# A change to a kernel

A Trainium2 kernel in raw Bass. Each change is traced through the code before it is run; then its result is given, and at the end why.

## The inputs

From the reference program:

~~~python
kernel_name = 'mk_gnn_ffn_d2_gnn_r8_8fb75c'
~~~

The reference program's inputs, by name, type and shape:

~~~text
x: float32 [1250, 512]
src: int32 [20000]
dst: int32 [20000]
edge_weight: float32 [20000]
L0_gnn_eps: float32 []
L0_gnn_W1: float32 [512, 1024]
L0_gnn_b1: float32 [1024]
L0_gnn_g1: float32 [1024]
L0_gnn_be1: float32 [1024]
L0_gnn_W2: float32 [1024, 512]
L0_gnn_b2: float32 [512]
L0_gnn_g2: float32 [512]
L0_gnn_be2: float32 [512]
L0_ffn_gate_w: float32 [1, 512, 8]
L0_ffn_experts: float32 [8, 512, 512]
L1_gnn_weight: float32 [512, 512]
L1_ffn_rw: float32 [7, 512]
L1_ffn_rb: float32 [7]
L1_ffn_w1: float32 [8, 512, 2048]
L1_ffn_b1: float32 [8, 2048]
L1_ffn_w2: float32 [8, 2048, 512]
L1_ffn_b2: float32 [8, 512]
~~~

## The kernel

This version passes the check below. Parts that the changes do not touch are left out, as marked.

~~~python
from contextlib import ExitStack
import numpy as np
import concourse.bass as bass
from concourse import mybir
F32 = mybir.dt.float32
F32R = mybir.dt.float32r
F16 = mybir.dt.float16
BF16 = mybir.dt.bfloat16
I32 = mybir.dt.int32
ACT = mybir.ActivationFunctionType
ALU = mybir.AluOpType
X = mybir.AxisListType.X
N = 1250
D = 512
TR = 125
NT = N // TR
EVEN_ROWS = 112
KD = D // 128
# ... lines 19 to 23 left out
SET = 3
# ... lines 25 to 39 left out
PLACES = 160
NP = NE * PLACES
CH = PLACES // 2
NG = NP // 128
# ... lines 44 to 66 left out
def shape_constants():
    c = np.zeros((128, C_END), np.float32)
# ... lines 69 to 92 left out
    digits = np.zeros((128, DG_END), np.float32)
    tried = np.zeros((128, len(SHIFTS) + 1), np.float32)
    for r, s in enumerate(SHIFTS):
# ... lines 96 to 132 left out
    def wait(self, n=None):
        self.engine.wait_ge(self.semaphore, self.n if n is None else n)
    def then(self, ins):
        n = self.mark(ins)
        self.wait()
        return n
# ... lines 139 to 143 left out
def phase_adjacency(nc, sem, g):
    RING = 3
# ... lines 146 to 165 left out
    E = room("column_onehot", [EB, RING, SET_PAIRS, COLUMNS], F32)
    L = room("low_onehot", [EB, RING, SET_PAIRS, 128], F32)
    LW = room("low_weighted", [EB, RING, SET_PAIRS, 128], F32)
# ... lines 169 to 194 left out
    var = sem("a_var")
    dev = sem("a_dev")
# ... lines 197 to 223 left out
    def bank(n, which):
        return g.psum[:, 2 * (n % RING) + which, 0:SET * COLUMNS]
    def piece(n, which, j):
        return g.psum[:, 2 * (n % RING) + which, j * COLUMNS:(j + 1) * COLUMNS]
# ... lines 228 to 235 left out
    with nc.Block() as block:
        @block.sync
        def _(sp):
# ... lines 239 to 246 left out
            for i in range(0, NT, 2):
                sp.dma_start(g.x_rows[0:EVEN_ROWS, i:i + 2, :], x_tiles[0:EVEN_ROWS, i:i + 2, :]).then_inc(g.x_loaded, 16)
            sp.dma_start(g.x_rows[EVEN_ROWS:TR, :, :], x_tiles[EVEN_ROWS:TR, :, :]).then_inc(g.x_loaded, 16)
        @block.vector
        def _(v):
            s = g.steps.on(v)
            s.mark(v.memset(g.zeros[:, :], 0.0))
# ... lines 254 to 256 left out
            s.then(v.tensor_scalar(win_i[:, :], raw_i[:, 1, :], float(WIN_MUL), 0.0, ALU.mult, ALU.add))
# ... lines 258 to 262 left out
            for a in range(4):
                at.spread = s.mark(v.tensor_scalar(spread[:, a, :], g.ones[0:EQ, 0:NW], extent[:, a:a + 1], None,
                                                   ALU.mult))
            v.wait_ge(src_loaded, 16)
            s.then(v.tensor_scalar(scaled_i[:, :], raw_i[:, 0, :], float(SRC_MUL), float(16 << SRC_SHIFT),
                                   ALU.mult, ALU.add))
            s.then(v.tensor_single_scalar(high_i[:, :], scaled_i[:, :], SRC_SHIFT, ALU.logical_shift_right))
            s.mark(v.scalar_tensor_tensor(out=keylow[:, 1, :], in0=high_i[:, :], scalar=-float(TR),
                                          in1=raw_i[:, 0, :], op0=ALU.mult, op1=ALU.add))
            s.then(v.scalar_tensor_tensor(out=part_key[:, :], in0=win_i[:, :], scalar=float(KEY - WIN),
                                          in1=raw_i[:, 1, :], op0=ALU.mult, op1=ALU.add))
            at.keyed = s.mark(v.scalar_tensor_tensor(out=keylow[:, 0, :], in0=high_i[:, :], scalar=float(WIN),
                                                     in1=part_key[:, :], op0=ALU.mult, op1=ALU.add))
# ... lines 276 to 279 left out
            s.then(v.scalar_tensor_tensor(out=meets[:, :], in0=ext[:, 1], scalar=g.rowno[0:NW, :],
                                          in1=meets1[:, :], op0=ALU.is_ge, op1=ALU.mult))
            s.mark(v.scalar_tensor_tensor(out=pick[:, 0, :], in0=meets[:, :], scalar=-256.0,
                                          in1=g.blkno[0:NW, :], op0=ALU.mult, op1=ALU.add))
            s.then(v.tensor_tensor(pick[:, 1, :], meets[:, :], g.blkno[0:NW, :], ALU.mult))
# ... lines 285 to 288 left out
            at.diag = s.mark(v.tensor_scalar(diag[:, :], g.ident[0:NW, 0:NW], lohi[:, 0:1], None, ALU.mult))
# ... lines 290 to 293 left out
            at.chosen = s.mark(v.tensor_tensor(
                chosen[:, :, :, :].rearrange("q h u w -> q (h u) w"),
                g.psum[0:EQ, 2, 0:NW].unsqueeze(1).to_broadcast(shape),
                g.slot_at[0:EQ, :].unsqueeze(2).to_broadcast(shape), ALU.is_equal))
# ... lines 298 to 303 left out
            first = [v.alloc_register(f"v_first{j}") for j in range(SET)]
# ... lines 305 to 311 left out
            for n in range(NSETS):
                pairs = pairs_of(n)
                windows = slice(n * SET, n * SET + pairs // SLOTS)
                if n == 0:
                    v.wait_ge(pair_copied, LOW_COPIED)
                if n >= RING:
                    v.wait_ge(used, n - RING + 1)
                shape = [EB, pairs, 128]
                v.tensor_tensor(L[:, n % RING, 0:pairs], g.lows[0:EB, :].unsqueeze(1).to_broadcast(shape),
                                g.pair_low[:, windows, :].rearrange("p w u -> p (w u)").unsqueeze(2).to_broadcast(shape),
                                ALU.is_equal).then_inc(low_made, 1)
                if n == 0:
                    v.wait_ge(turned, KEY_PICKED)
                    s.then(v.tensor_tensor(g.pair_key[:, :, :].rearrange("p w u -> p u w"),
                                           picked(PICK_KEY).rearrange("p (u w) -> p u w", u=SLOTS),
                                           g.w2k[0:EB, :].unsqueeze(1).to_broadcast([EB, SLOTS, NW]), ALU.subtract))
# ... lines 328 to 330 left out
                v.tensor_tensor(E[:, n % RING, 0:pairs], g.columns[0:EB, :].unsqueeze(1).to_broadcast(shape),
                                g.pair_key[:, windows, :].rearrange("p w u -> p (w u)").unsqueeze(2).to_broadcast(shape),
                                ALU.is_equal).then_inc(column_made, 1)
                v.reg_mov(need, m)
                with v.Fori(0, extra[n % LOAD]) as k:
                    lo = load_first(v, first, n)
# ... lines 337 to 351 left out
                if n in TILE_SET:
# ... lines 353 to 355 left out
                    v.bn_stats(g.stats[:, i, :], g.x_rows[:, i, :]).then_inc(stat, 1)
                if n == DEV_SET - 1:
                    s.mark(v.tensor_scalar(g.eps0[:, :], g.eps0[:, :], 1.0, None, ALU.add))
                    v.wait_ge(stat, NT)
                    for t in range(NT):
                        v.bn_aggr(g.meanvar[:, t, :], g.stats[:, t, :]).then_inc(var, 1)
            v.wait_ge(dev, 1)
            s.then(v.reciprocal(g.rstd[:, :], g.dev[:, :]))
            s.then(v.scalar_tensor_tensor(out=g.shift[:, :], in0=g.meanvar[:, :, 0], scalar=-1.0, in1=g.rstd[:, :],
                                          op0=ALU.mult, op1=ALU.mult))
# ... lines 366 to 368 left out
        def _(t):
            t.sem_inc(more_used, 2)
            t.sem_inc(drained, 2 * RING)
# ... lines 372 to 378 left out
            rows = [keylow[:, 0, :], keylow[:, 1, :], wraw[:, :]]
            for a, of in enumerate(rows):
# ... lines 381 to 392 left out
            for to, of in ((PICK_LOW, rows[1]), (PICK_KEY, rows[0]), (PICK_WEIGHT, rows[2])):
# ... lines 394 to 401 left out
            for n in range(NSETS):
# ... lines 403 to 409 left out
                if n in TILE_SET:
# ... lines 411 to 419 left out
                    for k in range(KD):
                        ins = t.transpose(g.psum[:, 6, k * TR:(k + 1) * TR], g.x_rows[:, i, k * 128:(k + 1) * 128],
# ... lines 422 to 433 left out
                for q in range(pairs):
                    t.matmul(piece(n, 0, q // SLOTS), ones_of(L[:, n % RING, q, :]), ones_of(E[:, n % RING, q, :]),
                             start=q == 0, stop=False, skip_group_check=True)
                by_scalar = (SET_PAIRS - HERE) * n
                for q in range(pairs):
# ... lines 439 to 442 left out
                    ins = t.matmul(piece(n, 1, q // SLOTS), LW[:, n % RING, q, :], E[:, n % RING, q, :],
# ... lines 444 to 455 left out
                for which in range(2):
                    ins = t.matmul(bank(n, which)[:, 0:128], g.zeros[0:EB, :], g.zeros[0:EB, :], start=False, stop=True,
# ... lines 458 to 460 left out
        def _(q):
            q.wait_ge(pair_copied, WEIGHT_COPIED)
            for n in range(NSETS):
                pairs = pairs_of(n)
                q.wait_ge(low_made, n + 1)
                if n >= RING:
                    q.wait_ge(used, n - RING + 1)
                for p in range(pairs - HERE, pairs):
                    w, u = n * SET + p // SLOTS, p % SLOTS
                    q.tensor_scalar(LW[:, n % RING, p, :], L[:, n % RING, p, :], g.pair_w[:, w, u:u + 1], None,
                                    ALU.mult).then_inc(weighted_here, 1)
        @block.scalar
        def _(a):
            def drain(n):
                a.wait_ge(summed, n + 1)
                windows = pairs_of(n) // SLOTS
                columns = slice(n * SET * WIN, (n * SET + windows) * WIN)
# ... lines 478 to 490 left out
            first = [a.alloc_register(f"a_first{j}") for j in range(SET)]
            m = a.alloc_register("more_weighted_blocks")
            a.reg_mov(m, 1)
            for n in range(NSETS):
# ... lines 495 to 498 left out
                if n >= RING:
                    a.wait_ge(used, n - RING + 1)
                for q in range(pairs - HERE):
                    w, u = n * SET + q // SLOTS, q % SLOTS
                    a.activation(LW[:, n % RING, q, :], L[:, n % RING, q, :], ACT.Copy,
                                 scale=g.pair_w[:, w, u:u + 1]).then_inc(weighted, 1)
                with a.Fori(0, extra[n % LOAD]) as k:
                    lo = load_first(a, first, n)
# ... lines 507 to 516 left out
                    a.wait_ge(x_gated, i)
                    a.activation(xT[:, :, :], g.psum[:, 6, 0:KD * TR].rearrange("p (k c) -> p k c", k=KD),
                                 ACT.Copy).then_inc(x_copied, 1)
                if n == DEV_SET:
                    a.wait_ge(var, NT)
                    a.activation(g.dev[:, :], g.meanvar[:, :, 1], ACT.Sqrt, bias=g.eps_col[0:TR, :]).then_inc(dev, 1)
                if n >= 1:
                    drain(n - 1)
            drain(NSETS - 1)
class NormSteps:
    LAG = 2
# ... lines 528 to 547 stand in the diff
        self.base = -NT
    def next_rows(self):
        self.base += NT
        return self
    def after(self, t):
        return self.base + t + 1
def deviation(a, g, sems, t):
    a.wait_ge(sems.var, sems.after(t))
    a.activation(g.dev[:, t:t + 1], g.meanvar[:, t, 1:2], ACT.Sqrt, bias=g.eps_col[0:TR, :]).then_inc(sems.dev, 1)
def norm_rows(a, g, to, t):
    return a.activation(to[:, t, :], g.x_rows[:, t, :], ACT.Identity, bias=g.shift[:, t:t + 1],
                        scale=g.rstd[:, t:t + 1])
def cut_products(t, out, stat, mov, start, stop, again=False):
    t.matmul(out, stat[0], mov[0], start=start, stop=False, skip_group_check=again)
    t.matmul(out, stat[0], mov[1], start=False, stop=False, skip_group_check=again)
    return t.matmul(out, stat[1], mov[0], start=False, stop=stop, skip_group_check=again)
def bn_scale_shift(v, s, g, var, dev, n, mean, var_ap, bias, gamma, beta, scale, shift, scratch):
    v.tensor_scalar(scratch[0], var_ap, EPS, None, ALU.add).then_inc(var, 1)
    s.then(v.tensor_tensor(scratch[1], mean, bias, ALU.add))
    s.then(v.tensor_tensor(scratch[1], bias, scratch[1], ALU.subtract))
    v.wait_ge(dev, n)
    s.then(v.reciprocal(scratch[3], scratch[2]))
    s.then(v.tensor_tensor(scale, scratch[3], gamma, ALU.mult))
    s.then(v.tensor_tensor(scratch[1], scratch[1], scale, ALU.mult))
def phase_gnn0(nc, sem, g):
# ... lines 573 to 576 left out
    R = g.rows_cut
# ... lines 578 to 591 left out
    r_hi = sem("g0_rhi")
    r_lo = sem("g0_rlo")
    residual = sem("g0_residual")
    scaled = sem("g0_scaled")
    normed = sem("g0_normed")
# ... lines 597 to 618 left out
    def r_at(k, part):
        return R[:, NT - 1 - k, part, :]
# ... lines 621 to 626 left out
    def W2_cut(k, part):
        return W2_first[:, k, part, :] if k < 2 else W2_rest[:, k - 2, part, :]
    with nc.Block() as block:
# ... lines 630 to 643 left out
        def _(q):
            for t in range(NT):
                q.wait_ge(normed, t + 1)
                q.tensor_tensor(g.x_rows[:, t, :], g.x_rows[:, t, :], g.xn[:, t, :], ALU.add).then_inc(residual, 1)
# ... lines 648 to 651 left out
            q.tensor_tensor(g.gate_part[:, :, :], by_tile, g.rstd[:, :].unsqueeze(2).to_broadcast(shape),
                            ALU.mult).then_inc(gate_step, 1)
            q.tensor_tensor(g.gate_base[:, :, :], g.shift[:, :].unsqueeze(2).to_broadcast(shape),
                            gate_sum.unsqueeze(1).to_broadcast(shape), ALU.mult).then_inc(gate_step, 1)
# ... lines 656 to 661 left out
        def _(a):
# ... lines 663 to 668 left out
            def drain1(m):
# ... lines 670 to 672 left out
                for b, (lo, hi) in enumerate(BLOCKS):
                    a.activation(g.h1[:, m, lo:hi], g.psum[:, bank1(m, b), 0:hi - lo], ACT.Relu,
                                 bias=bn.shift[:, m:m + 1], scale=bn.scale[:, m:m + 1]).then_inc(m1_drained, 1)
# ... lines 676 to 688 left out
            for i, (b, k) in enumerate(order0):
# ... lines 690 to 692 left out
                if b == 0:
                    norm_rows(a, g, g.xn, k).then_inc(normed, 1)
                    a.wait_ge(normed, k + 1)
                    a.activation(r_at(k, 0), g.xn[:, k, :], ACT.Identity).then_inc(r_hi, 1)
# ... lines 697 to 714 left out
        def _(t):
            for i, (b, k) in enumerate(order0):
# ... lines 717 to 719 left out
                if b == 0:
                    t.wait_ge(r_lo, k + 1)
                t.wait_ge(cut, i + 1)
                for d in range(KD):
                    ps = g.psum[:, bank0(b, d), 0:hi - lo]
                    f = slice(d * 128, (d + 1) * 128)
# ... lines 726 to 737 left out
            for m in range(KH0):
# ... lines 739 to 743 left out
                for b, (lo, hi) in enumerate(BLOCKS):
                    if m == 0 and b == 2:
                        t.wait_ge(lo_cut, 3 * KD)
                    for k in range(KD):
                        ins = cut_products(t, g.psum[:, bank1(m, b), 0:hi - lo],
# ... lines 749 to 751 left out
            for i, (b, k) in enumerate(order2):
# ... lines 753 to 761 left out
                for d in range(KD):
                    f = slice(d * 128, (d + 1) * 128)
                    ins = cut_products(t, g.psum[:, bank2(b, d), 0:hi - lo], (W2_cut(k, 0)[:, f], W2_cut(k, 1)[:, f]),
# ... lines 765 to 767 left out
                if k == KH0 - 1:
                    t.matmul(g.psum[:, bank2(b, 3), 0:2], g.zeros[:, :], g.zeros[:, 0:2], start=False,
                             stop=True, skip_group_check=True).then_inc(m2_summed, 1)
        @block.vector
        def _(v):
# ... lines 773 to 790 left out
            def norm1(m):
                v.wait_ge(m1_summed, m + 1)
                for b, (lo, hi) in enumerate(BLOCKS):
                    s.mark(v.bn_stats(bn.stats[:, b, :], g.psum[:, bank1(m, b), 0:hi - lo]))
                s.wait()
                s.then(v.bn_aggr(bn.mv[:, :], bn.stats[:, 0:3, :]))
                c = slice(m, m + 1)
# ... lines 798 to 800 left out
                v.tensor_tensor(bn.shift[:, c], bn.b[:, c], g.be1v[:, c], ALU.add).then_inc(m1_scaled, 1)
# ... lines 802 to 814 left out
            for t in range(NT):
                v.wait_ge(r_hi, t + 1)
                v.tensor_tensor(r_at(t, 1), g.xn[:, t, :], r_at(t, 0).bitcast(F32), ALU.subtract).then_inc(r_lo, 1)
            for t in range(NT):
                v.wait_ge(r_lo, t + 1)
                v.wait_ge(residual, t + 1)
                v.tensor_scalar(g.xn[:, t, :], g.xn[:, t, :], g.eps0[0:TR, :], None, ALU.mult).then_inc(scaled, 1)
# ... lines 822 to 838 left out
            for b, (lo, hi) in enumerate(BLOCKS):
                for d in range(KD):
                    v.wait_ge(m2_drained, KD * b + d + 1)
                    s.mark(v.bn_stats(bn.stats[:, d * 3 + b, :], g.yT[:, d, lo:hi]))
            s.wait()
            for d in range(KD):
                s.mark(v.bn_aggr(bn.mv4[:, d, :], bn.stats[:, 3 * d:3 * d + 3, :]))
# ... lines 846 to 849 left out
            v.tensor_tensor(bn.shift[:, 0:KD], bn.b[:, 0:KD], g.be2v[:, :], ALU.add).then_inc(m2_scaled, 1)
# ... lines 851 to 856 left out
def project(g):
    def produce(t, i, out):
        c = slice(i * TR, (i + 1) * TR)
        for k in range(KD):
            ins = cut_products(t, out, (g.gthi[:, k, c], g.gtlo[:, k, c]),
# ... lines 862 to 880 left out
        ins = t.transpose(g.psum[0:TR, turn_bank(i) + 1, j * TR:(j + 1) * TR],
                          g.A1T[0:TR, r, (c0 + j) * TR:(c0 + j + 1) * TR], g.ident[0:TR, 0:TR])
# ... lines 883 to 892 left out
def phase_route(nc, sem, g, produce, rows):
# ... lines 894 to 933 left out
    added = sem("c_added")
    stats = g.norm.next_rows()
    normed = sem("c_normed")
# ... lines 937 to 959 left out
    with nc.Block() as block:
        @block.vector
        def _(v):
            s = g.steps.on(v)
            lo, hi = BLOCKS[0]
            for d in range(KD // 2, KD):
                at.scaled = s.mark(v.tensor_scalar(g.yT[:, d, lo:hi], g.yT[:, d, lo:hi], g.bn.scale[:, d:d + 1],
                                                   g.bn.shift[:, d:d + 1], ALU.mult, ALU.add))
# ... lines 968 to 971 left out
            norm = NormSteps(v, s, g, stats)
            for i in range(NT + NormSteps.LAG):
                if i < NT:
                    v.wait_ge(produced, i + 1)
                    v.tensor_tensor(g.x_rows[:, i, :], g.x_rows[:, i, :], g.psum[0:TR, i % 4, :],
                                    ALU.add).then_inc(added, 1)
                    v.wait_ge(added, i + 1)
# ... lines 979 to 983 left out
                norm.step(i)
            def cut_rest(e, i):
                half = slice(i % 2 * 256, (i % 2 + 1) * 256)
# ... lines 987 to 990 left out
            v.wait_ge(stats.ready, stats.after(NT - 1))
            s.wait()
            s.mark(v.tensor_tensor(gates[:, :, :], gates[:, :, :], g.rstd[:, :].unsqueeze(2).to_broadcast(shape),
                                   ALU.mult))
            s.then(v.tensor_tensor(gate_shift[:, :, :], g.shift[:, :].unsqueeze(2).to_broadcast(shape),
                                   g.x_gates[:, NT * NE:(NT + 1) * NE].unsqueeze(1).to_broadcast(shape), ALU.mult))
            s.then(v.tensor_tensor(gates[:, :, :], gates[:, :, :], gate_shift[:, :, :], ALU.add))
            s.then(v.tensor_scalar(plan[:, :, :], gates[:, :, :], FLOOR, None, ALU.max))
            for i in range(SINKHORN):
# ... lines 1000 to 1002 left out
                s.then(v.reciprocal(rcol[:, :], g.psum[0:TR, 6, 0:NE]))
                s.then(v.tensor_tensor(plan[:, :, :], plan[:, :, :], rcol[:, :].unsqueeze(1).to_broadcast([TR, NT, NE]),
                                       ALU.mult))
                s.then(v.tensor_reduce(rowsum[:, :], plan[:, :, :], X, ALU.add))
                s.then(v.reciprocal(rrow[:, :], rowsum[:, :]))
                s.then(v.tensor_tensor(plan[:, :, :], plan[:, :, :], rrow[:, :].unsqueeze(2).to_broadcast([TR, NT, NE]),
                                       ALU.mult))
            at.planned = s.mark(v.tensor_copy(P16[:, :, :, :], plan[:, :, :].unsqueeze(3).to_broadcast(
                [TR, NT, NE, 16])))
            v.wait_ge(moved, SINKHORN + 2)
            for r, shift in enumerate(SHIFTS):
# ... lines 1014 to 1024 left out
                v.tensor_scalar(enough[:, :], count[:, :], g.digits[:, DG_TOP + r:DG_TOP + r + 1], float(2**shift),
                                ALU.is_ge, ALU.mult).then_inc(to_count, 1)
# ... lines 1027 to 1030 left out
            at.threshold = s.mark(v.tensor_scalar(diag[:, :], g.first16[:, :], bits[:, :].bitcast(F32), None, ALU.mult))
            v.wait_ge(back, 1)
            least = g.psum[0:TR, 7, 0:NE].unsqueeze(2).to_broadcast([TR, NE, NT])
# ... lines 1034 to 1038 left out
            def running():
                s.then(v.tensor_tensor_scan(flat(rank[:, :, :]), g.not_first_tile[0:TR, :],
                                            g.psum[0:TR, 6, 0:NE * NT], 0.0, ALU.mult, ALU.add))
# ... lines 1042 to 1044 left out
            s.then(v.tensor_scalar(need[:, :], need[:, :], -1.0, float(TOP), ALU.mult, ALU.add))
            s.then(v.tensor_tensor(rank[:, :, :], rank[:, :, :], need[:, :].unsqueeze(2).to_broadcast([TR, NE, NT]),
                                   ALU.is_le))
            s.then(v.tensor_tensor(rank[:, :, :], rank[:, :, :], equal[:, :, :], ALU.mult))
            s.then(v.tensor_tensor(chosen[:, :, :], above[:, :, :], rank[:, :, :], ALU.add))
            at.active = s.mark(v.scalar_tensor_tensor(out=active[:, :, :], in0=by_expert, scalar=0.5,
                                                      in1=chosen[:, :, :], op0=ALU.is_gt, op1=ALU.mult))
            s.then(v.tensor_reduce(is_out[:, :], chosen[:, :, :].rearrange("p e t -> p t e"), X, ALU.add))
            s.then(v.tensor_scalar(is_out[:, :], is_out[:, :], 1.0, None, ALU.add))
            s.then(v.reciprocal(is_out[:, :], is_out[:, :]))
            v.wait_ge(back, 3)
            running()
            s.then(v.tensor_tensor(rank[:, :, :], rank[:, :, :],
                                   g.place0[0:TR, :].unsqueeze(2).to_broadcast([TR, NE, NT]), ALU.add))
            s.then(v.tensor_tensor(rank[:, :, :], rank[:, :, :], active[:, :, :], ALU.mult))
# ... lines 1060 to 1066 left out
            s.then(v.tensor_tensor(hot_group[:, :, :], digits[:, 1, :].unsqueeze(2).to_broadcast([TR, NT, NG]),
                                   tables16[0:TR, C_G - C_Q:C_TOKEN - C_Q].unsqueeze(1).to_broadcast([TR, NT, NG]),
                                   ALU.is_equal))
            numbers = tables[0:TR, C_TOKEN - C_Q:].rearrange("p (t a) -> p t a", a=2)
            s.mark(v.tensor_tensor(token_part[:, :, :, :], hot_group[:, :, :].unsqueeze(3).to_broadcast([TR, NT, NG, 2]),
                                   numbers.unsqueeze(2).to_broadcast([TR, NT, NG, 2]), ALU.mult))
            at.hot = s.mark(v.tensor_tensor(hot_place[:, :, :], digits[:, 0, :].unsqueeze(2).to_broadcast([TR, NT, 128]),
                                            tables16[0:TR, 0:128].unsqueeze(1).to_broadcast([TR, NT, 128]),
                                            ALU.is_equal))
            s.mark(v.scalar_tensor_tensor(out=g.share[:, :], in0=place[:, :], scalar=1.0, in1=is_out[:, :],
                                          op0=ALU.min, op1=ALU.mult))
# ... lines 1078 to 1082 left out
        def _(t):
# ... lines 1084 to 1096 left out
            for i in range(NT):
# ... lines 1098 to 1102 left out
                if i >= 4:
                    t.wait_ge(added, i - 3)
# ... lines 1105 to 1111 left out
            t.wait_ge(added, NT)
# ... lines 1113 to 1157 left out
        def _(a):
            def apply(b, d):
                lo, hi = BLOCKS[b]
                a.activation(g.yT[:, d, lo:hi], g.yT[:, d, lo:hi], ACT.Relu, bias=g.bn.shift[:, d:d + 1],
# ... lines 1162 to 1169 left out
            for i in range(NT + 2):
                j = i - 2
                if i < NT:
                    deviation(a, g, stats, i)
# ... lines 1174 to 1176 left out
                if 0 <= j < NT:
                    a.wait_ge(stats.ready, stats.after(j))
                    norm_rows(a, g, rows, j).then_inc(normed, 1)
# ... lines 1180 to 1193 left out
        def _(sp):
            for e in range(2):
                sp.dma_start(g.eraw[:, e], g.experts[e].rearrange("(k p) d -> p k d", p=128)).then_inc(
                    g.w_loaded[e], 16)
            sp.dma_start(tables[:, :], g.consts_d[:, C_Q:C_END]).then_inc(tables_in, 16)
            for t in range(NT):
                sp.wait_ge(normed, t + 1)
                sp.dma_start(g.c_d[t * TR:(t + 1) * TR, :], g.c_rows[:, t, :]).then_inc(g.c_stored, 16)
            for e in range(2):
                sp.wait_ge(w_lo, len(SHIFTS) * (e + 1))
                sp.dma_start(g.eraw[:, e], g.experts[e + 2].rearrange("(k p) d -> p k d", p=128)).then_inc(
# ... lines 1205 to 1210 stand in the diff
        self.lo_cut = sem("g1_lo")
        self.used = sem("g1_used")
# ... lines 1213 to 1219 stand in the diff
        if i >= self.RING:
            a.wait_ge(self.used, i - self.RING + 1)
        a.activation(g.a1hi[:, i % self.RING, 0:hi - lo], g.A1T[0:TR, k, lo:hi], ACT.Copy).then_inc(self.hi_cut, 1)
    def scalar_drain(self, a, b):
        g, (lo, hi) = self.g, BLOCKS[b]
        a.wait_ge(self.summed, b + 1)
# ... lines 1226 to 1234 stand in the diff
        g, (b, k) = self.g, self.order[i]
        lo, hi = BLOCKS[b]
        v.wait_ge(self.hi_cut, i + 1)
        v.tensor_tensor(g.a1lo[:, i % self.RING, 0:hi - lo], g.A1T[0:TR, k, lo:hi],
                        g.a1hi[:, i % self.RING, 0:hi - lo].bitcast(F32), ALU.subtract).then_inc(self.lo_cut, 1)
    def vector_drain(self, v, b):
        g, (lo, hi) = self.g, BLOCKS[b]
        for d in range(KD):
            v.wait_ge(self.t_hi, b * KD + d + 1)
# ... lines 1244 to 1268 stand in the diff
                         stop=True, skip_group_check=True).then_inc(self.summed, 1)
def phase_experts(nc, sem, g):
    turned = sem("x_turned")
    x_hi = sem("x_hi")
    x_lo = sem("x_lo")
    w_hi = sem("x_whi")
    w_lo = sem("x_wlo")
# ... lines 1276 to 1282 stand in the diff
    normed = sem("x_normed")
    r_hi = sem("x_rhi")
    r_lo = sem("x_rlo")
    w2_in = sem("x_w")
    wt = sem("x_wt")
    wt_hi = sem("x_wt_hi")
    wt_lo = sem("x_wt_lo")
    gather = Gather1(sem, g)
    def arrival(i):
        return i if i < 2 else 1 + i // 2
    def cut_buffers(e):
        return (g.ewhi0, g.ewlo0) if e % 2 == 0 else (g.ewhi1, g.ewlo1)
    with nc.Block() as block:
        @block.gpsimd
        def _(q):
            q.wait_ge(g.c_stored, 16 * NT)
            for i in range(NG):
                q.indirect_dma_start(g.g_rows[:, i, :], None, g.c_d[:, :],
                                     bass.IndirectOffsetOnAxis(ap=g.token_of[:, i:i + 1], axis=0),
                                     bounds_check=N - 1, oob_is_err=False).then_inc(back[arrival(i)], 16)
            for i in range(4):
                q.wait_ge(stored[i], 16 * 4)
            q.wait_ge(x_lo, NG)
# ... lines 1306 to 1312 stand in the diff
                if c % 2 == 0 and 4 <= c // 2 + 3 < NE:
                    e = c // 2 + 3
                    sp.wait_ge(w_lo, e - 3)
                    sp.dma_start(g.eraw[:, e % 2], g.experts[e].rearrange("(k p) d -> p k d", p=128)).then_inc(
                        g.w_loaded[e % 2], 16)
                if c == NG:
                    sp.wait_ge(x_lo, NG)
                    sp.dma_start(g.W_rows[:, :, :], g.gnn1_weight.rearrange("(o p) d -> p o d", p=128)).then_inc(w2_in, 16)
                sp.wait_ge(copied, c + 1)
                sp.dma_start(g.results_d[c * CH:(c + 1) * CH, :], g.y_rows[:, c % 4, :]).then_inc(stored[c % 4], 16)
        @block.scalar
        def _(a):
# ... lines 1325 to 1334 left out
            for e in range(NE):
                if 1 <= e < NE - 1:
                    cut_w(e + 1)
                for h in range(2):
                    c = 2 * e + h
                    a.wait_ge(summed, c + 1)
                    if c >= 4:
                        a.wait_ge(stored[c % 4], 16 * (c // 4))
                    a.activation(g.y_rows[:, c % 4, :], g.psum[0:CH, 4 + c % 4, :], ACT.Copy).then_inc(copied, 1)
                    if c + 2 < NG:
                        cut_x(c + 2)
# ... lines 1346 to 1358 stand in the diff
        @block.vector
        def _(v):
            def cut_w(e):
                hi, lo = cut_buffers(e)
                v.wait_ge(w_hi, e - 1)
                v.tensor_tensor(lo[:, :, :], g.eraw[:, e % 2], hi[:, :, :].bitcast(F32),
                                ALU.subtract).then_inc(w_lo, 1)
            s = g.steps.on(v)
            def cut_x(i):
                v.wait_ge(x_hi, i + 1)
                c = slice(i * 128, (i + 1) * 128)
                v.tensor_tensor(g.gxlo[:, :, c], g.psum[:, i % 4, :].rearrange("p (k c) -> p k c", k=KD),
                                g.gxhi[:, :, c].bitcast(F32), ALU.subtract).then_inc(x_lo, 1)
            cut_x(0)
            cut_x(1)
            for e in range(NE):
                if 1 <= e < NE - 1:
                    cut_w(e + 1)
                for i in (2 * e + 2, 2 * e + 3):
                    if i < NG:
                        cut_x(i)
            for k in range(KD):
                v.wait_ge(wt_hi, k + 1)
# ... lines 1382 to 1400 stand in the diff
            def turn_x(i):
                t.wait_ge(back[arrival(i)], 16 if i < 2 else 32)
                if i >= 4:
                    t.wait_ge(x_lo, i - 3)
                for k in range(KD):
                    ins = t.transpose(g.psum[:, i % 4, k * 128:(k + 1) * 128],
                                      g.g_rows[:, i, k * 128:(k + 1) * 128], g.ident[:, :])
                ins.then_inc(turned, 1)
            turn_x(0)
            turn_x(1)
            for e in range(NE):
# ... lines 1412 to 1414 left out
                for h in range(2):
# ... lines 1416 to 1420 left out
                    at = slice(c * CH, (c + 1) * CH)
                    for k in range(KD):
                        ins = cut_products(t, g.psum[0:CH, 4 + c % 4, :], (g.gxhi[:, k, at], g.gxlo[:, k, at]),
                                           (hi[:, k, :], lo[:, k, :]), k == 0, k == KD - 1)
                    ins.then_inc(summed, 1)
                    if c + 2 < NG:
                        turn_x(c + 2)
            t.wait_ge(w2_in, 16)
            for k in range(KD):
                for o in range(KD):
                    ins = t.transpose(g.psum[:, k, o * 128:(o + 1) * 128],
                                      g.W_rows[:, o, k * 128:(k + 1) * 128], g.ident[:, :])
# ... lines 1433 to 1439 stand in the diff
FORMS = 20
WFORMS = 18
def tree_buffers(nc, g, low, middle, high):
    room = Room(nc, low)
    xf_at = room.next
    g.xf = room("f_xT", [128, KD, NPAD], F32)
    over = Room(nc, xf_at)
    g.w2hi = over("w2_hi", [128, 2, 2, D], F32R)
    g.w2lo = over("w2_lo", [128, 2, 2, D], F32R)
    g.b2b = over("b2_by_token", [128, 2, D], F32)
    room.next = max(room.next, over.next)
# ... lines 1451 to 1458 left out
        hi = room(f"w1_forms_hi{n}", [128, WFORMS, 128], F32R)
        at = room.next
        lo = room(f"w1_forms_lo{n}", [128, WFORMS, 128], F32R)
# ... lines 1462 to 1484 left out
def counts(names):
    return {name: i + 1 for i, name in enumerate(names.split())}
def phase_tree(nc, sem, g, produce, rows):
    LAG = 3
# ... lines 1489 to 1494 left out
    added = sem("f_added")
    stats = g.norm.next_rows()
    normed = sem("f_normed")
# ... lines 1498 to 1537 left out
    FORM_AT = {form: i for i, form in enumerate(FORM_ORDER)}
    SUMS = counts("A B F8 E F16 F F1 F5 H I F6 C F11 F7 F18 G F15 F10 F3 F14 F9 F13 F17 F4 F19 F2 F12")
    PART_AT = {name: 2 + i for i, name in enumerate("HICGEFAB")}
# ... lines 1541 to 1570 left out
    def tile_blocks(i):
        return [b for b, (lo, hi) in enumerate(TBLOCKS) if lo < (i + 1) * TR and hi > i * TR]
# ... lines 1573 to 1580 left out
    def store_out(eng, i):
        eng.wait_ge(y_added, y_count(LASTQ, i))
        for lo, hi in ((0, EVEN_ROWS), (EVEN_ROWS, TR)):
            eng.dma_start(g.out[i * TR + lo:i * TR + hi, :], g.x_rows[lo:hi, i, :]).then_inc(out_stored, 16)
# ... lines 1585 to 1591 left out
    def part(name):
# ... lines 1593 to 1596 left out
    with nc.Block() as block:
# ... lines 1598 to 1633 left out
        def _(q):
# ... lines 1635 to 1670 left out
            q.tensor_tensor(g.pairs[:, :, :].rearrange("p t (n b) -> p t n b", n=2),
                            g.branch[:, :, :, 0:1].to_broadcast([TR, NT, 2, 2]), by_node[:, :, 1:3, :],
                            ALU.mult).then_inc(leaf_step, 1)
            q.wait_ge(leaf_step, 1)
            q.tensor_tensor(g.leaf[:, :, :].rearrange("p t (n b) -> p t n b", n=4),
                            g.pairs[:, :, :].unsqueeze(3).to_broadcast([TR, NT, 4, 2]), by_node[:, :, 3:7, :],
                            ALU.mult).then_inc(leaf_made, 1)
# ... lines 1678 to 1680 left out
        def _(a):
            def form_highs(p, *after):
                for name in after:
# ... lines 1684 to 1702 left out
            for i in range(NT + 3):
                j = i - 2
                if 0 <= j < NT:
                    a.wait_ge(stats.ready, stats.after(j))
                    norm_rows(a, g, rows, j).then_inc(normed, 1)
# ... lines 1708 to 1713 left out
                if i < NT:
                    deviation(a, g, stats, i)
# ... lines 1716 to 1821 left out
        def _(t):
            def turn(i):
                t.wait_ge(normed, i + 1)
                if i >= 3:
                    t.wait_ge(moved, i - 2)
                for k in range(KD):
                    ins = t.transpose(g.psum[:, turned_bank(i), k * TR:(k + 1) * TR],
                                      rows[:, i, k * 128:(k + 1) * 128], g.ident[0:TR, 0:TR])
# ... lines 1830 to 1844 left out
            def multiply(G, bank, form, start=False):
# ... lines 1846 to 1848 left out
                return cut_products(t, g.psum[:, bank, 0:TBW], (g.whi[G % 2][:, w, :], g.wlo[G % 2][:, w, :]),
                                    (form_high(at, at + 1)[:, 0, :], g.xlo[:, at, :]), start, True, again=not start)
            def second(Q, i, ms):
                at = slice(i * TR, (i + 1) * TR)
                for m in ms:
# ... lines 1854 to 1862 left out
                    ins = cut_products(t, g.psum[0:TR, i % Y_BANKS, :], (hhi[:, m, at], hlo[:, m, at]),
# ... lines 1864 to 1924 left out
            for i in range(NT):
                if i >= 4:
                    t.wait_ge(added, i - 3)
                produce(t, i, g.psum[0:TR, i % 4, :]).then_inc(produced, 1)
                if i >= LAG:
                    turn(i - LAG)
# ... lines 1931 to 1941 left out
            t.wait_ge(added, 8)
            plain(0, 1)
            turn(9)
            t.wait_ge(added, NT)
# ... lines 1946 to 1971 left out
        def _(v):
# ... lines 1973 to 2040 left out
            def add_b2(Q):
                e = Q // 4
                if Q == 0:
                    v.wait_ge(leaf_made, 1)
                    v.wait_ge(normed, NT)
                if Q % 4 == 0:
                    v.wait_ge(b2_in, 16 * (e + 1))
                for i in B2_TILES[Q % 4]:
# ... lines 2049 to 2052 left out
                    v.scalar_tensor_tensor(out=g.x_rows[:, i, :], in0=g.b2b[0:TR, e % 2, :],
                                           scalar=g.leaf[:, i, e:e + 1], in1=g.x_rows[:, i, :],
                                           op0=ALU.mult, op1=ALU.add).then_inc(b2_added, 1)
            def add_y(Q, i):
# ... lines 2057 to 2062 left out
                v.scalar_tensor_tensor(out=g.x_rows[:, i, :], in0=g.psum[0:TR, i % Y_BANKS, :],
                                       scalar=g.leaf[:, i, e:e + 1], in1=g.x_rows[:, i, :],
                                       op0=ALU.mult, op1=ALU.add).then_inc(y_added, 1)
# ... lines 2066 to 2072 left out
            def less_both(to, a, b):
                v.scalar_tensor_tensor(out=to, in0=a, scalar=-1.0, in1=b, op0=ALU.mult,
# ... lines 2075 to 2082 left out
            norm = NormSteps(v, s, g, stats)
            v.memset(g.xf[:, :, N:NPAD], 0.0).then_inc(x_pad, 1)
            for i in range(NT + LAG):
                if i < NT:
                    v.wait_ge(produced, i + 1)
                    v.tensor_tensor(g.x_rows[:, i, :], g.x_rows[:, i, :], g.psum[0:TR, i % 4, :],
                                    ALU.add).then_inc(added, 1)
                    v.wait_ge(added, i + 1)
                norm.step(i)
                if i == 5:
                    w_rest(1)
                if i == 10:
                    v.wait_ge(moved, 7)
                    less_both(part("A"), x_block(3, 2), x_block(3, 1))
                if i == 11:
                    v.wait_ge(x_sum, SUMS["A"])
                    total(part("B"), part("A"), ALU.subtract, x_block(2, 2))
                    total(form_sum(8), x_block(2, 2), ALU.add, x_block(3, 2))
                    total(part("E"), part("A"), ALU.add, x_block(1, 2))
            v.wait_ge(x_sum, SUMS["E"])
            less_both(form_sum(16), x_block(1, 1), part("E"))
            total(part("F"), part("B"), ALU.subtract, x_block(2, 1))
# ... lines 2105 to 2110 left out
            total(part("H"), form_sum(5), ALU.subtract, part("A"))
            v.wait_ge(x_sum, SUMS["H"])
            total(part("I"), part("H"), ALU.add, x_block(0, 1))
            v.wait_ge(x_sum, SUMS["I"])
            total(form_sum(6), x_block(0, 2), ALU.add, part("I"))
            total(part("C"), x_block(1, 1), ALU.subtract, form_sum(1))
            v.wait_ge(x_sum, SUMS["C"])
            total(form_sum(11), part("B"), ALU.add, part("C"))
            total(form_sum(7), part("F"), ALU.subtract, x_block(2, 0))
            v.wait_ge(x_sum, SUMS["F7"])
            total(form_sum(18), part("A"), ALU.subtract, form_sum(7))
            total(part("G"), form_sum(5), ALU.subtract, x_block(0, 0))
            v.wait_ge(x_sum, SUMS["G"])
            total(form_sum(15), x_block(3, 0), ALU.subtract, part("G"))
# ... lines 2125 to 2134 left out
            total(form_sum(17), part("A"), ALU.subtract, form_sum(3))
            total(form_sum(4), x_block(3, 2), ALU.subtract, form_sum(9))
            total(form_sum(19), form_sum(1), ALU.subtract, part("F"))
# ... lines 2138 to 2222 left out
def gnn_ffn_kernel(nc, x, src, dst, edge_weight, gnn0_eps, gnn0_W1, gnn0_b1, gnn0_g1, gnn0_be1, gnn0_W2,
                   gnn0_b2, gnn0_g2, gnn0_be2, gate_w, experts, gnn1_weight, rw, rb, w1, b1, w2, b2,
                   consts_d, bits_d, out):
    with ExitStack() as ctx:
        def sem(name):
            return ctx.enter_context(nc.semaphore(name))
# ... lines 2229 to 2235 left out
        g.psum = ctx.enter_context(nc.psum_tensor("psum", [128, 8, 512], F32))
        g.x_loaded, g.W2_loaded = sem("x_loaded"), sem("W2_loaded")
        g.steps = Steps(sem("vector_steps"))
        g.norm = NormSems(sem)
# ... lines 2240 to 2261 left out
        g.zeros = keep("zeros", [128, 128], BF16)
# ... lines 2263 to 2266 left out
        g.share = keep("share", [TR, NT], F32)
        g.token_of = keep("token_of_place", [128, NG], I32)
        g.place_from = keep("place_from", [TR, NT], I32)
        g.stats = keep("stats", [TR, NT, 6], F32)
        g.meanvar = keep("meanvar", [TR, NT, 2], F32)
        g.dev = keep("dev", [TR, NT], F32)
        g.shift = keep("norm_shift", [TR, NT], F32)
        g.eps_col = keep("eps_col", [128, 1], F32)
        g.rstd = keep("rstd", [TR, NT], F32)
        bn = g.bn = Record()
        bn.stats = keep("bn_stats", [128, 12, 6], F32)
# ... lines 2278 to 2284 left out
        bn.shift = keep("bn_shift", [128, KH0], F32)
        g.route_small = keep.next
        assert keep.next + 32 * 20 <= X_AT, keep.next
        g.x_rows = Room(nc, X_AT)("x_rows", [TR, NT, D], F32)
# ... lines 2289 to 2305 left out
        g.rows_cut = room("xn_hi_lo", [TR, NT, 2, D], F32R)
# ... lines 2307 to 2329 left out
        g.gxhi = room("xT_by_place_hi", [128, KD, NP], F32R)
        g.gxlo = room("xT_by_place_lo", [128, KD, NP], F32R)
# ... lines 2332 to 2335 left out
        g.fetched_rows = Room(nc, fetched_at)("fetched_rows", [TR, NT, D], F32)
        g.c_d = nc.dram_tensor("c_rows_d", (N, D), F32).ap()
        g.results_d = nc.dram_tensor("expert_results_d", (NP, D), F32).ap()
# ... lines 2339 to 2342 left out
        g.xn1 = Room(nc, room.next)("d_rows", [TR, NT, D], F32)
# ... lines 2344 to 2350 left out
        g.r1hi = room("d_rows_hi", [TR, NT, D], F32R)
        f_rows_at = room.next - ROWS
        g.r1lo = room("d_rows_lo", [TR, NT, D], F32R)
        g.a1hi = room("A1_hi", [TR, 3, BW], F32R)
        g.a1lo = room("A1_lo", [TR, 3, BW], F32R)
# ... lines 2356 to 2385 left out
~~~

## The check

Each version is built for the chip and then run in the instruction-level simulator with its race detector on. The run must end, and the outputs must be finite and agree with the reference within bounds. A version can fail by a data race, a semaphore race, a deadlock, NaN or inf, wrong values, a read of memory that it has not written, or a refusal by the build. The simulator fills memory that was never written with NaN and refuses most reads of bytes that still belong to an earlier tile.

## Change 1, to the kernel above

~~~diff
--- before.py
+++ after.py
@@ -528,20 +528,27 @@
     def __init__(self, v, s, g, sems):
         self.v, self.s, self.g, self.sems = v, s, g, sems
         self.stat = {}
-    def step(self, i):
+    def alone(self, i):
+        v, s, g = self.v, self.s, self.g
+        s.then(v.bn_stats(g.stats[:, i, :], g.x_rows[:, i, :]))
+        v.bn_aggr(g.meanvar[:, i, :], g.stats[:, i, :]).then_inc(self.sems.var, 1)
+        self.finish(i)
+    def finish(self, t):
+        v, g = self.v, self.g
+        v.wait_ge(self.sems.dev, self.sems.after(t))
+        v.reciprocal(g.rstd[:, t:t + 1], g.dev[:, t:t + 1]).then_inc(self.sems.inverse, 1)
+        v.wait_ge(self.sems.inverse, self.sems.after(t))
+        v.scalar_tensor_tensor(out=g.shift[:, t:t + 1], in0=g.meanvar[:, t, 0:1], scalar=-1.0,
+                               in1=g.rstd[:, t:t + 1], op0=ALU.mult, op1=ALU.mult).then_inc(self.sems.ready, 1)
+    def step(self, i, first=0):
         v, s, g = self.v, self.s, self.g
         if i < NT:
             self.stat[i] = s.mark(v.bn_stats(g.stats[:, i, :], g.x_rows[:, i, :]))
-        if 0 <= i - 1 < NT:
+        if first <= i - 1 < NT:
             s.wait(self.stat[i - 1])
             v.bn_aggr(g.meanvar[:, i - 1, :], g.stats[:, i - 1, :]).then_inc(self.sems.var, 1)
-        if 0 <= i - self.LAG < NT:
-            t = i - self.LAG
-            v.wait_ge(self.sems.dev, self.sems.after(t))
-            v.reciprocal(g.rstd[:, t:t + 1], g.dev[:, t:t + 1]).then_inc(self.sems.inverse, 1)
-            v.wait_ge(self.sems.inverse, self.sems.after(t))
-            v.scalar_tensor_tensor(out=g.shift[:, t:t + 1], in0=g.meanvar[:, t, 0:1], scalar=-1.0,
-                                   in1=g.rstd[:, t:t + 1], op0=ALU.mult, op1=ALU.mult).then_inc(self.sems.ready, 1)
+        if first <= i - self.LAG < NT:
+            self.finish(i - self.LAG)
 class NormSems:
     def __init__(self, sem):
         self.var, self.dev, self.inverse, self.ready = (sem("norm_" + n) for n in ("var", "dev", "inverse", "ready"))
@@ -1205,6 +1212,7 @@
                     g.w_loaded[e], 16)
 class Gather1:
     RING = 3
+    EARLY = 3
     def __init__(self, sem, g):
         self.g = g
         self.hi_cut = sem("g1_hi")
@@ -1213,7 +1221,10 @@
         self.summed = sem("g1_summed")
         self.t_hi = sem("g1_thi")
         self.t_lo = sem("g1_tlo")
-        self.order = [(b, k) for b in range(3) for k in range(NT)]
+        both = [(b, k) for k in range(NT - 2) for b in range(2)]
+        self.order = both + [(b, k) for b in range(2) for k in (NT - 2, NT - 1)] + [(2, k) for k in range(NT)]
+    def chunks_behind(self, k):
+        return range(2 * k + 1, 2 * k + 3) if k else ()
     def scalar_chunk(self, a, i):
         g, (b, k) = self.g, self.order[i]
         lo, hi = BLOCKS[b]
@@ -1226,9 +1237,10 @@
         for d in range(KD):
             a.activation(g.gthi[:, d, lo:hi], g.psum[:, b % 2 * 4 + d, 0:hi - lo], ACT.Copy).then_inc(self.t_hi, 1)
     def scalar_rest(self, a):
-        for i in range(NT, 3 * NT):
-            if i % NT == 2:
-                self.scalar_drain(a, i // NT - 1)
+        self.scalar_drain(a, 0)
+        for i in range(2 * NT + 1, 3 * NT):
+            if i == 2 * NT + 2:
+                self.scalar_drain(a, 1)
             self.scalar_chunk(a, i)
         self.scalar_drain(a, 2)
     def vector_chunk(self, v, i):
@@ -1244,25 +1256,37 @@
             v.tensor_tensor(g.gtlo[:, d, lo:hi], g.psum[:, b % 2 * 4 + d, 0:hi - lo],
                             g.gthi[:, d, lo:hi].bitcast(F32), ALU.subtract).then_inc(self.t_lo, 1)
     def vector_rest(self, v):
-        for i in range(NT, 3 * NT):
-            if i % NT == 3:
-                self.vector_drain(v, i // NT - 1)
+        self.vector_drain(v, 0)
+        for i in range(2 * NT + 1, 3 * NT):
+            if i == 2 * NT + 2:
+                self.vector_drain(v, 1)
             self.vector_chunk(v, i)
         self.vector_drain(v, 2)
-    def tensor(self, t, rows_cut):
+    def tensor(self, t, rows_hi, rows_lo):
         g = self.g
         for i, (b, k) in enumerate(self.order):
             lo, hi = BLOCKS[b]
-            if b == 0:
-                t.wait_ge(rows_cut, k + 1)
-            if k == 0 and b == 2:
+            moving = (g.a1hi[:, i % self.RING, 0:hi - lo], g.a1lo[:, i % self.RING, 0:hi - lo])
+            def out(d):
+                return g.psum[:, b % 2 * 4 + d, 0:hi - lo]
+            def rows(part, d):
+                return part[:, k, d * 128:(d + 1) * 128]
+            if b == 2 and k == 0:
                 t.wait_ge(self.t_lo, KD)
             t.wait_ge(self.lo_cut, i + 1)
-            for d in range(KD):
-                f = slice(d * 128, (d + 1) * 128)
-                ins = cut_products(t, g.psum[:, b % 2 * 4 + d, 0:hi - lo], (g.r1hi[:, k, f], g.r1lo[:, k, f]),
-                                   (g.a1hi[:, i % self.RING, 0:hi - lo], g.a1lo[:, i % self.RING, 0:hi - lo]),
-                                   k == 0, k == NT - 1)
+            if i == 0:
+                t.wait_ge(rows_hi, 1)
+                for d in range(KD):
+                    t.matmul(out(d), rows(g.r1hi, d), moving[0], start=True, stop=False)
+                    t.matmul(out(d), rows(g.r1hi, d), moving[1], start=False, stop=False)
+                t.wait_ge(rows_lo, 1)
+                for d in range(KD):
+                    ins = t.matmul(out(d), rows(g.r1lo, d), moving[0], start=False, stop=False)
+            else:
+                if b == 0:
+                    t.wait_ge(rows_lo, k + 1)
+                for d in range(KD):
+                    ins = cut_products(t, out(d), (rows(g.r1hi, d), rows(g.r1lo, d)), moving, k == 0, k == NT - 1)
             ins.then_inc(self.used, 1)
             if k == NT - 1:
                 t.matmul(g.psum[:, b % 2 * 4 + 3, 0:2], g.zeros[:, :], g.zeros[:, 0:2], start=False,
@@ -1276,7 +1300,11 @@
     summed = sem("x_summed")
     copied = sem("x_copied")
     stored = [sem("x_stored0"), sem("x_stored1"), sem("x_stored2"), sem("x_stored3")]
-    fetched = [sem(f"x_fetched{i}") for i in range(NT // 2)]
+    FETCHES = ((0,), (1,), (2, 3), (4, 5), (6, 7), (8, 9))
+    DIRECT = 2
+    IDLE = 32
+    fetched = [sem(f"x_fetched{i}") for i in range(len(FETCHES))]
+    fetch_of = {t: i for i, tiles in enumerate(FETCHES) for t in tiles}
     back = [sem(f"x_back{i}") for i in range(NG // 2 + 1)]
     added = sem("x_added")
     stats = g.norm.next_rows()
@@ -1306,7 +1334,7 @@
             for t in range(NT):
                 q.indirect_dma_start(g.fetched_rows[:, t, :], None, g.results_d[:, :],
                                      bass.IndirectOffsetOnAxis(ap=g.place_from[:, t:t + 1], axis=0),
-                                     bounds_check=NP - 1, oob_is_err=False).then_inc(fetched[t // 2], 16)
+                                     bounds_check=NP - 1, oob_is_err=False).then_inc(fetched[fetch_of[t]], 16)
         @block.sync
         def _(sp):
             for c in range(2 * NE):
@@ -1346,13 +1374,22 @@
             for k in range(KD):
                 a.wait_ge(wt, k + 1)
                 a.activation(g.WThi[:, k, :], g.psum[:, k, :], ACT.Copy).then_inc(wt_hi, 1)
-            for t in range(NT + 2):
-                if t >= 2:
+            for i in range(4):
+                a.wait_ge(stored[i], 16 * 4)
+            for i in range(gather.EARLY):
+                gather.scalar_chunk(a, i)
+            for t in range(DIRECT):
+                deviation(a, g, stats, t)
+                a.wait_ge(stats.ready, stats.after(t))
+                norm_rows(a, g, g.r1hi, t).then_inc(r_hi, 1)
+            for t in range(DIRECT, NT + 2):
+                if t >= DIRECT + 2:
                     a.wait_ge(stats.ready, stats.after(t - 2))
                     norm_rows(a, g, g.xn1, t - 2).then_inc(normed, 1)
-                    a.wait_ge(normed, t - 1)
+                    a.wait_ge(normed, t - 2 - DIRECT + 1)
                     a.activation(g.r1hi[:, t - 2, :], g.xn1[:, t - 2, :], ACT.Copy).then_inc(r_hi, 1)
-                    gather.scalar_chunk(a, t - 2)
+                for i in gather.chunks_behind(t - 2):
+                    gather.scalar_chunk(a, i)
                 if t < NT:
                     deviation(a, g, stats, t)
             gather.scalar_rest(a)
@@ -1382,19 +1419,33 @@
                 v.tensor_tensor(g.WTlo[:, k, :], g.psum[:, k, :], g.WThi[:, k, :].bitcast(F32),
                                 ALU.subtract).then_inc(wt_lo, 1)
             norm = NormSteps(v, s, g, stats)
-            for t in range(NT + 3):
+            def add_fetched(t):
+                v.wait_ge(fetched[fetch_of[t]], 16 * len(FETCHES[fetch_of[t]]))
+                v.scalar_tensor_tensor(out=g.x_rows[:, t, :], in0=g.fetched_rows[:, t, :],
+                                       scalar=g.share[:, t:t + 1], in1=g.x_rows[:, t, :],
+                                       op0=ALU.mult, op1=ALU.add).then_inc(added, 1)
+                v.wait_ge(added, t + 1)
+            def rows_lo(t):
+                v.wait_ge(r_hi, t + 1)
+                v.tensor_tensor(g.r1lo[:, t, :], g.xn1[:, t, :], g.r1hi[:, t, :].bitcast(F32),
+                                ALU.subtract).then_inc(r_lo, 1)
+            for i in range(gather.EARLY):
+                gather.vector_chunk(v, i)
+            for t in range(DIRECT):
+                add_fetched(t)
+                norm.alone(t)
+                v.wait_ge(stats.ready, stats.after(t))
+                s.then(v.tensor_scalar(g.xn1[:, t, :], g.x_rows[:, t, :], g.rstd[:, t:t + 1], g.shift[:, t:t + 1],
+                                       ALU.mult, ALU.add))
+                rows_lo(t)
+            for t in range(DIRECT, NT + 3):
                 if t < NT:
-                    v.wait_ge(fetched[t // 2], 32)
-                    v.scalar_tensor_tensor(out=g.x_rows[:, t, :], in0=g.fetched_rows[:, t, :],
-                                           scalar=g.share[:, t:t + 1], in1=g.x_rows[:, t, :],
-                                           op0=ALU.mult, op1=ALU.add).then_inc(added, 1)
-                    v.wait_ge(added, t + 1)
-                norm.step(t)
-                if t >= 3:
-                    v.wait_ge(r_hi, t - 2)
-                    v.tensor_tensor(g.r1lo[:, t - 3, :], g.xn1[:, t - 3, :], g.r1hi[:, t - 3, :].bitcast(F32),
-                                    ALU.subtract).then_inc(r_lo, 1)
-                    gather.vector_chunk(v, t - 3)
+                    add_fetched(t)
+                norm.step(t, DIRECT)
+                if t - 3 >= DIRECT:
+                    rows_lo(t - 3)
+                for i in gather.chunks_behind(t - 3):
+                    gather.vector_chunk(v, i)
             gather.vector_rest(v)
         @block.tensor
         def _(t):
@@ -1433,7 +1484,10 @@
                 ins.then_inc(wt, 1)
             t.wait_ge(wt_lo, KD)
             t.wait_ge(copied, 2 * NE)
-            gather.tensor(t, r_lo)
+            for i in range(IDLE):
+                t.matmul(g.psum[:, 4 + i % 4, :].rearrange("p (c d) -> p c d", c=4), g.zeros[:, :],
+                         g.zeros[:, :].unsqueeze(1).to_broadcast([128, 4, 128]), start=True, stop=True)
+            gather.tensor(t, r_hi, r_lo)
 PAIRS = HID1 // 256
 STEPS = 48
 NPAD = 3 * TBW
~~~

### Trace

1. Hunks in diff order.
 - `NormSteps`: adds `alone` and `finish`; `step(i, first)` skips tiles below `first`. Touches `stats`, `meanvar`, `rstd`, `shift`, and semaphores var, dev, inverse, ready.
 - `Gather1`: `EARLY = 3`, a new `order`, and `chunks_behind`. Touches the order of the ring slots of `a1hi` and `a1lo` (`i % 3`).
 - `scalar_rest` and `vector_rest`: start at chunk 2*NT+1 = 21, with drains of blocks 0 and 1 around it.
 - `tensor`: chunk 0 is split by `rows_hi` and `rows_lo`; blocks 0 and 1 interleave in banks 0-3 and 4-7.
 - `phase_experts`: `FETCHES`, `DIRECT = 2`, `IDLE = 32`, `fetch_of`; the gather's increments are re-keyed.
 - Scalar: waits on `stored`, three early chunks, two direct tiles, then a loop over t = 2..11.
 - Vector: three early chunks, two direct tiles written to `xn1`, then a loop over t = 2..12.
 - Tensor queue: 32 idle matmuls into banks 4-7.

2. `NormSteps`. `alone(0)` runs `bn_stats`, waits through `s.then`, runs `bn_aggr` with var, then `finish(0)` waits for dev. Scalar issues `deviation` 0, which waits for var after(0). Tile 1 is the same. In the loop, `step(2, 2)` only does `bn_stats(2)`, since 2 <= 1 is false; `step(3, 2)` aggregates tile 2; `step(4, 2)` finishes tile 2. The semaphores count 11..20 without a gap.

3. `order` by hand. `both` has 16 entries: 0=(0,0), 1=(1,0), 2=(0,1), 3=(1,1), up to 15=(1,7). Then 16=(0,8), 17=(0,9), 18=(1,8), 19=(1,9), and 20..29=(2,0..9). Block 0 finishes at 17 and block 1 at 19, so `summed` rises in block order as `scalar_drain` expects.

4. Scalar's chunk sequence. The early loop gives chunks 0, 1, 2. At t = 2, `chunks_behind(0)` is `()` by `if k else ()`. At t = 3, k = 1 gives 3 and 4. A middle trip t = 7, k = 5, gives 11 and 12. The last, t = 11, k = 9, gives 19 and 20. `scalar_rest` continues at 21. Every chunk appears once, and `hi_cut` reaches i+1 after chunk i.

5. Could scalar's slot waits lock against the vector loop? Chunk 2k+2 waits for `used` at 2k, so chunk 2k-1 must finish; that is (1, k-1) in the interleaved part and needs `r_lo` at k. Vector gives `rows_lo(k-1)` at its t = k+2 (for k = 1 and 2 in the direct loop), and its own wait is for `r_hi` k, which scalar issued earlier. For chunk 20, `used` 18 needs (0,9) and `rows_lo(9)`, which needs `r_hi` 10; scalar issues that at t = 11 before the chunks. No cycle is seen here.

6. Vector's chunk sequence. The early loop gives 0, 1, 2, and `lo_cut` becomes 3. The main loop is `for t in range(DIRECT, NT + 3)`, and `for i in gather.chunks_behind(t - 3)` stands outside `if t - 3 >= DIRECT`. At t = 2 the argument is -1. Is that guarded? `return range(2 * k + 1, 2 * k + 3) if k else ()` tests only truth, and -1 is true. The range is range(-1, 1), which yields -1 and 0. At t = 3 the argument is 0 and nothing follows; at t = 4 come 3 and 4, as intended. So two extra vector chunks run at t = 2.

7. What do the extra chunks do? `vector_chunk(v, -1)`: `self.order[-1]` is (2, 9), a legal Python index. `v.wait_ge(self.hi_cut, 0)` holds at once. The slot is -1 % 3 = 2. It writes `g.a1lo[:, 2, ...]` with `A1T` row tile 9, block 2, minus `a1hi` slot 2, which holds chunk 2's block 0, tile 1. The result is meaningless for chunk 2. Then `vector_chunk(v, 0)` waits for `hi_cut` 1, rewrites slot 0 with the same values, and `lo_cut` ends at 5 rather than 3.

8. Does anything order those writes after the tensor queue's reads? Tensor reads `a1lo` slot 2 in chunk 2 after `lo_cut` 3 and `r_lo` 2. Both are reached before vector's t = 2 trip, `r_lo` 2 by `rows_lo(1)` in the direct loop. The vector path from `rows_lo(1)` to the stray write waits on `fetched`, `added` and at most `stats` semaphores; none comes from the tensor queue. The link back from tensor that guards the ring's slots is `used`, awaited by scalar for chunks 3 and later, and the stray chunks ask for `hi_cut` 0 and 1. So the write to slot 2 and the matmul read of slot 2 have no order between them, and neither do the write to slot 0 and chunk 0's read.

9. A second consequence. Tensor's chunk 3 waits `lo_cut` 4 and chunk 4 waits `lo_cut` 5; both are met by the stray increments. Chunk 3 = (1,1) has b = 1, so it has no `rows_lo` wait either. It can read `a1hi` and `a1lo` slot 0 before scalar and vector fill it with chunk 3. The skew of two lasts to chunk 29, so tensor is no longer ordered behind its `a1lo` writer anywhere. This too is an unordered access, on the same ring.

10. Remaining places.
 - Fetch counts: tiles 0 and 1 have one semaphore each and wait 16; pairs wait 32, the full count of both transfers. The Trainium skill's DMA page says only the full count means that the data landed, and this is respected.
 - Idle matmuls: `zeros` is BF16 [128,128], broadcast to 512 columns, one bank each, after `t.wait_ge(copied, 2 * NE)`, so banks 4-7 are drained. Block 1 later begins with `start` at k = 0, which per the PSUM page clears the bits and overwrites.
 - Direct tiles: `r1hi` comes straight from the activation, and `r1lo` is `xn1` minus that, with `xn1` awaited by `s.then` and `r_hi` by `rows_lo`.
 - The lines that place `A1T` and the reused rooms are left out; the finding does not rest on them.

11. Weighing. The stray pass at t = 2 is fixed at build time, so it occurs on every run. Its first effect is an unordered rewrite of `a1lo` slots 2 and 0 against the matmuls that read them, followed by reads of slot 0 ahead of its writers. Wrong values would also follow if the run went on, but the race detector should object first. No hang is expected, since the counts run ahead rather than behind. The forecast is a data race on `a1lo`.

Verdict before the run: it fails with a data race (chance of passing: 3 in 100).

### Result

The version failed with a data race.

~~~text
RaceCondition: Single-core race (core 0)
WRITE(A1_lo_8295) without proper synchronization with prior op READ(A1_lo_8295) which is PE instruction #2111, but this WRITE is only synchronized with PE instructions through #2044.
Prior Instruction I-9257 :  PE Matmult out=[dt.float32@psum_set+1536:[[4096, 128], [1, 418]]] in=[dt.float32r@A1_lo_8295_set+836:[[1254, 125], [1, 418]], dt.float32r@d_rows_hi_8292_set+896:[[5120, 125], [1, 128]]] start_tensor_calc=False stop_tensor_calc=False tile_size=(128, 128) tile_position=(0, 0) 
Current Instruction I-8717 : DVE TensorTensor wait:S[g1_hi]>=0 out=[dt.float32r@A1_lo_8295_set+836:[[1254, 125], [1, 416]]] in=[dt.float32@A1T_82_set+12354:[[12800, 125], [1, 416]], dt.float32@A1_hi_8294_set+836:[[1254, 125], [1, 416]]] op=AluOpType.subtract  update:S[g1_lo]++1
~~~

## Trying a fix

Steps 6 to 8 found this fault. I-8717 is their stray `vector_chunk(v, -1)`: it waits `g1_hi` >= 0, takes block 2's 416 columns and writes `A1_lo` at +836, slot 2. I-9257 is chunk 2's 418-column read there. The guard must reject -1 as well as 0.

~~~diff
--- before.py
+++ after.py
@@ -1225,5 +1225,5 @@
         self.order = both + [(b, k) for b in range(2) for k in (NT - 2, NT - 1)] + [(2, k) for k in range(NT)]
     def chunks_behind(self, k):
-        return range(2 * k + 1, 2 * k + 3) if k else ()
+        return range(2 * k + 1, 2 * k + 3) if k > 0 else ()
     def scalar_chunk(self, a, i):
         g, (b, k) = self.g, self.order[i]
~~~

With `k > 0`, vector runs chunks 0 to 2 early, 3 to 20 for k = 1 to 9, then 21 to 29, once each, so `lo_cut` again equals the chunk number plus one. Scalar never passes a negative k and is unchanged. Each write of `a1lo` again follows `hi_cut`, which follows `used`. The remaining risk is a second fault in left-out buffer placement or in the direct tiles, which the first message could have hidden. Chance of passing: 85 in 100.

The patched version passed the check.

The run confirms that the patch cures the fault: `k > 0` removes both stray chunks, gives up nothing of the change, and serves both callers. The patched version was not run on a chip. The forecast's "Each write of `a1lo` again follows `hi_cut`, which follows `used`" is false for chunks 0 to 2: `if i >= self.RING` gives them no `used` wait, and as first fills of their slots they need none.

## Why change 1 failed

The rule that decides the case comes from the message: a write must be ordered behind the earlier read of the same bytes. In this ring the order runs from `used` through scalar's wait at `i >= self.RING` to `hi_cut`, so the stray chunks, which ask for `hi_cut` 0 and 1, get none: scalar makes those counts before its first wait on `used`. A wait for a count that follows such a wait keeps the order even where the count is already reached. Before the change, `gather.vector_chunk(v, t - 3)` stood inside `if t >= 3`, and no negative index reached it.

A chip could be harmed too: the code leaves the engines unordered, the Trainium skill's page "Trainium Architecture — The Big Picture" calls unsynchronised access to the same memory a real hazard, and `lo_cut` running two ahead lets PE read some slots before vector fills them. The chip was not run.

The trace in hindsight. Steps 6 to 8 decided it and hold: the truth test on -1, the slot and the count that the stray chunk asks for, and the missing order against PE.

Step 9 is right about chunk 3: `lo_cut` 4 is met by the stray chunk -1, so nothing orders scalar's fill or vector's before the read. Its word "anywhere" is false. Chunks 0 to 2 get their `lo_cut` counts from their true writers, before the stray chunks. Chunk 4 = (0, 2) and the later chunks of block 0 wait for `r_lo` k + 1, which vector gives in `rows_lo(k)`, after it has issued their `a1lo` writes. Chunks such as 3 and 5, of block 1, have no such wait and do lose the order.

The skew of step 9 comes from the same two stray chunks, so the patched version lacks it. The result settles the doubts of steps 3 to 5 and 10 in the simulator only, through the patched version.

To carry over. When a software-pipelined loop passes `t - lag` to a helper that returns work for index k, evaluate the helper at the loop's first trips, negative k included: a bare truth test lets -1 through, and Python indexing and modulo then accept it silently.
